# Shorter tail of the attention phase: the last head group's value product taken straight from the transposed probabilities, with the closing projections, stores and waits rearranged around it

A Trainium2 kernel in raw Bass, reviewed for correctness before it was run.

## The reference

~~~python
import numpy as np
import jax
import jax.numpy as jnp
def _softmax(x, axis=-1):
    return jax.nn.softmax(x, axis=axis)
def _gelu(x):
    return jax.nn.gelu(x, approximate=True)
def _silu(x):
    return jax.nn.silu(x)
def _sigmoid(x):
    return jax.nn.sigmoid(x)
def _layernorm(x, axis=-1, eps=1e-05):
    m = jnp.mean(x, axis=axis, keepdims=True)
    v = jnp.var(x, axis=axis, keepdims=True)
    return (x - m) / jnp.sqrt(v + eps)
def _scatter_add(tgt, idx, src, axis=0):
    return tgt.at[idx].add(src)
def _segment_sum(src, seg, n):
    return jax.ops.segment_sum(src, seg, n)
kernel_name = 'mk_xattn_seq_d1_seqx_r2_14dead'
def setup_inputs(seed: int=0):
    np.random.seed(seed)
    _w = jnp.asarray
    def _rec_inputs():
        import jax
        import jax.numpy as jnp
        _rk = jax.random.key(seed)
        x = -0.0001233 + 1 * jax.random.normal(jax.random.fold_in(_rk, 1), (32, 512, 640), jnp.float32)
        _lenS = 512 - jax.random.randint(jax.random.fold_in(_rk, 7), (32,), 0, max(1, 512 // 4) + 1, jnp.int32)
        _lenS2 = 77 - jax.random.randint(jax.random.fold_in(_rk, 8), (32,), 0, max(1, 77 // 4) + 1, jnp.int32)
        _ctx_2048P = jax.random.normal(jax.random.fold_in(_rk, 11), (32, 16, 1024), jnp.float32)
        _ctx_2048c = jax.random.dirichlet(jax.random.fold_in(_rk, 511), 0.3 * jnp.ones((16,), jnp.float32), (32, 77))
        _ctx_2048t = jnp.einsum('bsk,bkd->bsd', _ctx_2048c, _ctx_2048P)
        _ctx_2048t = _ctx_2048t * jax.lax.rsqrt(jnp.mean(jnp.square(_ctx_2048t)) + 1e-12) * 0.953939
        ctx_2048 = 0.00266749 + 0.998873 * (_ctx_2048t + 0.3 * jax.random.normal(jax.random.fold_in(_rk, 611), (32, 77, 1024), jnp.float32))
        return (x, ctx_2048)
    x, ctx_2048 = _rec_inputs()
    def _L0_xattn_setup():
        import jax, jax.numpy as jnp
        import numpy as np
        B, S, C = (2, 2048, 640)
        CA = 1024
        HEADS = 20
        HD = C // HEADS
        N_TXT, N_OBJ, N_OTH, N_IP = (77, 4, 4, 16)
        SCALE_OBJ = SCALE_OTH = SCALE_IP = 1.0
        RESCALE = 1.0
        def _heads(x):
            b, l, _ = x.shape
            return x.reshape(b, l, HEADS, HD).transpose(0, 2, 1, 3)
        def _merge(x):
            b, h, l, d = x.shape
            return x.transpose(0, 2, 1, 3).reshape(b, l, h * d)
        def _sdpa(q, k, v):
            scale = 1.0 / np.sqrt(HD).astype(np.float32)
            s = jnp.einsum('bhqd,bhkd->bhqk', q, k) * scale
            p = jax.nn.softmax(s, axis=-1)
            return jnp.einsum('bhqk,bhkd->bhqd', p, v)
        key = jax.random.key(seed)
        ks = jax.random.split(key, 16)
        g = lambda k, shp, fan: jax.random.normal(k, shp, jnp.float32) / np.sqrt(fan).astype(np.float32)
        return {'hidden_states': jax.random.normal(ks[0], (B, S, C), jnp.float32), 'encoder_hidden_states': jax.random.normal(ks[1], (B, N_TXT + N_OBJ + N_OTH + N_IP, CA), jnp.float32), 'to_q_w': g(ks[2], (C, C), C), 'to_k_w': g(ks[3], (CA, C), CA), 'to_v_w': g(ks[4], (CA, C), CA), 'to_k_object_w': g(ks[5], (CA, C), CA), 'to_v_object_w': g(ks[6], (CA, C), CA), 'to_k_others_w': g(ks[7], (CA, C), CA), 'to_v_others_w': g(ks[8], (CA, C), CA), 'to_k_ip_w': g(ks[9], (CA, C), CA), 'to_v_ip_w': g(ks[10], (CA, C), CA), 'to_out_w': g(ks[11], (C, C), C), 'to_out_b': jnp.zeros((C,), jnp.float32)}
    _L0_xattn_all = _L0_xattn_setup()
    _L0_xattn_in = {k: v for k, v in _L0_xattn_all.items() if k in ('to_q_w', 'to_k_w', 'to_v_w', 'to_k_object_w', 'to_v_object_w', 'to_k_others_w', 'to_v_others_w', 'to_k_ip_w', 'to_v_ip_w', 'to_out_w', 'to_out_b')}
    del _L0_xattn_all
    return {'x': x, 'ctx_2048': ctx_2048, 'L0_xattn_to_q_w': _L0_xattn_in['to_q_w'], 'L0_xattn_to_k_w': _L0_xattn_in['to_k_w'], 'L0_xattn_to_v_w': _L0_xattn_in['to_v_w'], 'L0_xattn_to_k_object_w': _L0_xattn_in['to_k_object_w'], 'L0_xattn_to_v_object_w': _L0_xattn_in['to_v_object_w'], 'L0_xattn_to_k_others_w': _L0_xattn_in['to_k_others_w'], 'L0_xattn_to_v_others_w': _L0_xattn_in['to_v_others_w'], 'L0_xattn_to_k_ip_w': _L0_xattn_in['to_k_ip_w'], 'L0_xattn_to_v_ip_w': _L0_xattn_in['to_v_ip_w'], 'L0_xattn_to_out_w': _L0_xattn_in['to_out_w'], 'L0_xattn_to_out_b': _L0_xattn_in['to_out_b']}
def reference(x, ctx_2048, L0_xattn_to_q_w, L0_xattn_to_k_w, L0_xattn_to_v_w, L0_xattn_to_k_object_w, L0_xattn_to_v_object_w, L0_xattn_to_k_others_w, L0_xattn_to_v_others_w, L0_xattn_to_k_ip_w, L0_xattn_to_v_ip_w, L0_xattn_to_out_w, L0_xattn_to_out_b):
    import jax
    import jax.numpy as jnp
    def _L0_xattn_ref(hidden_states, encoder_hidden_states, to_q_w, to_k_w, to_v_w, to_k_object_w, to_v_object_w, to_k_others_w, to_v_others_w, to_k_ip_w, to_v_ip_w, to_out_w, to_out_b):
        import jax, jax.numpy as jnp
        import numpy as np
        B, S, C = (2, 2048, 640)
        CA = 1024
        HEADS = 20
        HD = C // HEADS
        N_TXT, N_OBJ, N_OTH, N_IP = (77, 4, 4, 16)
        SCALE_OBJ = SCALE_OTH = SCALE_IP = 1.0
        RESCALE = 1.0
        def _heads(x):
            b, l, _ = x.shape
            return x.reshape(b, l, HEADS, HD).transpose(0, 2, 1, 3)
        def _merge(x):
            b, h, l, d = x.shape
            return x.transpose(0, 2, 1, 3).reshape(b, l, h * d)
        def _sdpa(q, k, v):
            scale = 1.0 / np.sqrt(HD).astype(np.float32)
            s = jnp.einsum('bhqd,bhkd->bhqk', q, k) * scale
            p = jax.nn.softmax(s, axis=-1)
            return jnp.einsum('bhqk,bhkd->bhqd', p, v)
        residual = hidden_states
        end = N_TXT
        ehs_txt = encoder_hidden_states[:, :end]
        ehs_obj = encoder_hidden_states[:, end:end + N_OBJ]
        ehs_oth = encoder_hidden_states[:, end + N_OBJ:end + N_OBJ + N_OTH]
        ehs_ip = encoder_hidden_states[:, end + N_OBJ + N_OTH:]
        q = _heads(hidden_states @ to_q_w)
        h_txt = _sdpa(q, _heads(ehs_txt @ to_k_w), _heads(ehs_txt @ to_v_w))
        h_obj = _sdpa(q, _heads(ehs_obj @ to_k_object_w), _heads(ehs_obj @ to_v_object_w))
        h_oth = _sdpa(q, _heads(ehs_oth @ to_k_others_w), _heads(ehs_oth @ to_v_others_w))
        h_ip = _sdpa(q, _heads(ehs_ip @ to_k_ip_w), _heads(ehs_ip @ to_v_ip_w))
        out = _merge(h_txt) + SCALE_OBJ * _merge(h_obj) + SCALE_OTH * _merge(h_oth) + SCALE_IP * _merge(h_ip)
        out = out @ to_out_w + to_out_b
        out = (out + residual) / RESCALE
        return out
    x = _L0_xattn_ref(x, ctx_2048, L0_xattn_to_q_w, L0_xattn_to_k_w, L0_xattn_to_v_w, L0_xattn_to_k_object_w, L0_xattn_to_v_object_w, L0_xattn_to_k_others_w, L0_xattn_to_v_others_w, L0_xattn_to_k_ip_w, L0_xattn_to_v_ip_w, L0_xattn_to_out_w, L0_xattn_to_out_b)
    return x
_drawn_inputs = setup_inputs
def setup_inputs(seed=0):
    import zlib
    import numpy as np
    out = dict(_drawn_inputs(seed))
    spreads = {'L0_xattn_to_out_b': (0.0, 0.1)}
    factors = {}
    for name, (base, spread) in spreads.items():
        noise = np.random.default_rng([zlib.crc32(name.encode()), seed]).standard_normal(out[name].shape)
        drawn = base * np.exp(spread * noise) if base else spread * noise
        out[name] = jnp.asarray(drawn.astype(out[name].dtype))
    for name, factor in factors.items():
        out[name] = (out[name] * factor).astype(out[name].dtype)
    return out
~~~

## The kernel before

This version passed the check below.

~~~python
import concourse.bass as bass
from concourse import mybir
from contextlib import ExitStack
F32, F32R = mybir.dt.float32, mybir.dt.float32r
ALU = mybir.AluOpType
ACT = mybir.ActivationFunctionType
AX = mybir.AxisListType
B, S, C = 32, 512, 640
N_TXT, CA = 77, 1024
HD = 32
P = 128
CC = C // P
KC = CA // P
QT = S // P
HG = P // HD
GK = HG * N_TXT
SQ = 32
KB = -(-N_TXT // SQ)
ROW = (HG - 1) * N_TXT + KB * SQ + 1
CQ = C // (P // SQ)
CK = CA // (P // SQ)
SCALE = HD ** -0.5
TOK = B * N_TXT
HALF = C // 2
DMA = 16
TB = 256
BLOCKS = -(-TOK // TB)
LAST = TOK - (BLOCKS - 1) * TB
WSLOTS = 8
BANKS = 8
OUTS = 4
CTILES = TB // P
def orders(*steps):
    return [[(word[0], int(word[1:] or 0)) for word in step.split()] for step in steps]
TENSOR = orders("S Q0 Q1 Q2 Q3 Q4 P3 V",
                "S Q0 Q1 Q2 Q3 Q4 P4 V",
                "S Q0 Q1 Q2 Q3 Q4 O0 V",
                "S Q0 Q1 Q2 Q3 Q4 O1 V",
                "S O2 Q0 Q1 Q2 Q3 Q4 V")
SCALAR = orders("S0 S1 S2 S3 D3 V",
                "S0 S1 S2 S3 V",
                "S0 S1 S2 S3 V",
                "S0 S1 S2 S3 E0 X0 X1 X2 X3 X4 V",
                "S0 S1 S2 S3 E1 E2 V")
VECTOR = orders("M W Z0 R0 Q R1 T0 Z1 R2 T1 R3 T2 Z2 T3 P3",
                "M W Z3 R0 Q R1 T0 Y0 R2 T1 R3 T2 Y1 T3 P4",
                "M W Z4 R0 Q R1 T0 Y2 R2 T1 R3 T2 Y3 T3 O0",
                "M W Y4 R0 Q R1 T0 R2 T1 R3 T2 T3 X0 X1 O1",
                "M X2 X3 X4 W R0 R1 T0 O2 R2 T1 Q R3 T2 T3")
POOL = orders(*["N0 N1 N2 N3"] * CC)
XT = 3
def tokens_of(j):
    return LAST if j == BLOCKS - 1 else TB
def cross_attention(nc, x, ctx, wq, wk, wv, wo, bias, out):
    k_scratch = nc.dram_tensor("k_scratch", (C, TOK), F32, kind="Internal").ap()
    v_scratch = nc.dram_tensor("v_scratch", (TOK, C), F32, kind="Internal").ap()
    p_scratch = nc.dram_tensor("p_scratch", (2, KB, P, HG * P), F32, kind="Internal").ap()
    with ExitStack() as stack:
        def sbuf(name, shape, dtype=F32):
            return stack.enter_context(nc.sbuf_tensor(name, shape, dtype))
        kept = {
            "x_raw": sbuf("x_raw", [P, 2, S // SQ, CQ]),
            "wq": sbuf("wq_split", [P, 2, CC, C], F32R),
            "wo": sbuf("wo_split", [P, 2, CC, C], F32R),
        }
        x_loaded = stack.enter_context(nc.semaphore("x_loaded"))
        x_v = x.rearrange("b (n q) (i c) -> b i q n c", q=SQ, i=P // SQ)
        out_v = out.rearrange("b (n q) (i c) -> b i q n c", q=SQ, i=P // SQ)
        project_context(nc, ctx, wq, wk, wv, wo, kept, k_scratch, v_scratch, x_v, x_loaded)
        attend(nc, x_v, bias, out_v, kept, k_scratch, v_scratch, p_scratch, x_loaded)
def project_context(nc, ctx, wq, wk, wv, wo, kept, k_scratch, v_scratch, x_v, x_loaded):
    with ExitStack() as stack:
        def sbuf(name, shape, dtype=F32):
            return stack.enter_context(nc.sbuf_tensor(name, shape, dtype))
        def sem(name):
            return stack.enter_context(nc.semaphore(name))
        I = P // SQ
        wq_s, wo_s = kept["wq"], kept["wo"]
        stage = kept["x_raw"][:, :, :, :].rearrange("p a n c -> p (a n c)").rearrange("p (w c) -> p w c", c=C)
        wk_s = sbuf("wk_split", [P, 2, KC, C], F32R)
        wv_s = sbuf("wv_split", [P, 2, KC, C], F32R)
        ctx_raw = sbuf("ctx_raw", [P, 2, TB // SQ, CK])
        ctx_turned = sbuf("ctx_turned", [P, 2, 2, TB])
        ctx_t = [sbuf(f"ctx_t{i}", [P, 2, KC, TB], F32R) for i in range(2)]
        kv_out = sbuf("kv_out", [P, OUTS, HALF])
        bank = [stack.enter_context(nc.psum_tensor(f"p1_bank{i}", [P, 512], F32)) for i in range(BANKS)]
        LOADS = ([(wk, k, 2) for k in range(0, KC, 2)] + [(wv, k, 2) for k in range(0, KC, 2)]
                 + [(wq, 0, 2), (wq, 2, 2), (wq, 4, 1)] + [(wo, 0, 2), (wo, 2, 2), (wo, 4, 1)])
        CHUNKS = [(load, dram, k0 + k) for load, (dram, k0, count) in enumerate(LOADS) for k in range(count)]
        WK, WV, WQ, WO = (range(a, b) for a, b in
                          ((0, KC), (KC, 2 * KC), (2 * KC, 2 * KC + CC), (2 * KC + CC, 2 * KC + 2 * CC)))
        SPLIT_INTO = [wk_s] * KC + [wv_s] * KC + [wq_s] * CC + [wo_s] * CC
        def staged(n):
            chunk = stage[:, n % WSLOTS, :]
            return chunk.rearrange("p (i k s) -> p k i s", i=I, s=SQ) if n in WO else chunk
        def split_part(n, part):
            chunk = SPLIT_INTO[n][:, part, CHUNKS[n][2], :]
            return chunk.rearrange("p (k i s) -> p k i s", i=I, s=SQ) if n in WO else chunk
        w_loaded = [sem(f"w_loaded{i}") for i in range(len(LOADS))]
        w_high, w_split = sem("w_high"), sem("w_split")
        first_loaded = [sem(f"first_loaded{i}") for i in range(2)]
        c_loaded = [sem(f"c_loaded{i}") for i in range(2)]
        t_turned, t_high, t_split = sem("t_turned"), sem("t_high"), sem("t_split")
        unit_done, unit_copied = sem("unit_done"), sem("unit_copied")
        unit_stored = [sem(f"unit_stored{i}") for i in range(OUTS)]
        ctx_v = ctx.rearrange("(n q) (i c) -> i q n c", q=SQ, i=I)
        TU = KC // 2
        VU = CTILES * 2
        def v_units(j):
            return [(t0, min(P, tokens_of(j) - t0), hf) for t0 in range(0, tokens_of(j), P) for hf in range(2)]
        def first_unit(kind, j):
            if j < 2:
                return CC * j if kind == "K" else 2 * CC + VU * j
            return (CC + VU) * j + (CC if kind == "V" else 0)
        block = stack.enter_context(nc.Block())
        @block.sync
        def _(sp):
            def load_block(j):
                if j >= 2:
                    sp.wait_ge(t_turned, TU * (j - 1))
                n0, n1 = j * TB // SQ, (j * TB + tokens_of(j)) // SQ
                for i in range(I):
                    sp.dma_start(ctx_raw[i * SQ:(i + 1) * SQ, j % 2, 0:n1 - n0, :], ctx_v[i][:, n0:n1, :])\
                      .then_inc(c_loaded[j % 2], DMA)
            def load_weights(which):
                for load in which:
                    dram, k0, count = LOADS[load]
                    n = CHUNKS.index((load, dram, k0))
                    if n + count > WSLOTS:
                        sp.wait_ge(w_split, n + count - WSLOTS)
                    w0 = n % WSLOTS
                    if dram is wo:
                        for w in range(count):
                            sp.dma_start(stage[:, (n + w) % WSLOTS, :], wo[(k0 + w) * P:(k0 + w + 1) * P, :])\
                              .then_inc(w_loaded[load], DMA)
                    else:
                        rows = dram.rearrange("(i k s) c -> i s k c", i=I, s=SQ)
                        for i in range(I):
                            sp.dma_start(stage[i * SQ:(i + 1) * SQ, w0:w0 + count, :], rows[i][:, k0:k0 + count, :])\
                              .then_inc(w_loaded[load], DMA)
            def load_first_half(half):
                c0 = half * CK // 2
                for i in range(I):
                    sp.dma_start(ctx_raw[i * SQ:(i + 1) * SQ, 0, :, c0:c0 + CK // 2],
                                 ctx_v[i][:, 0:TB // SQ, c0:c0 + CK // 2]).then_inc(first_loaded[half], DMA)
            load_first_half(0)
            load_weights(range(0, 2))
            load_first_half(1)
            load_weights(range(2, 4))
            load_block(1)
            load_weights(range(4, 8))
            load_block(2)
            load_weights(range(8, 11))
            load_block(3)
            load_weights(range(11, 14))
            load_block(4)
            sp.wait_ge(w_split, len(CHUNKS))
            for i in range(I):
                sp.dma_start(kept["x_raw"][i * SQ:(i + 1) * SQ, 0, :, :], x_v[0][i]).then_inc(x_loaded, DMA)
            for j in range(5, BLOCKS):
                load_block(j)
        @block.gpsimd
        def _(pool):
            def store_keys(j):
                tokens = tokens_of(j)
                for m in range(CC):
                    n = first_unit("K", j) + m
                    pool.wait_ge(unit_copied, n + 1)
                    pool.dma_start(k_scratch[m * P:(m + 1) * P, bass.ds(j * TB, tokens)],
                                   kv_out[:, n % OUTS, 0:tokens]).then_inc(unit_stored[n % OUTS], DMA)
            def store_values(j):
                for u, (t0, rows, hf) in enumerate(v_units(j)):
                    n = first_unit("V", j) + u
                    pool.wait_ge(unit_copied, n + 1)
                    pool.dma_start(v_scratch[bass.ds(j * TB + t0, rows), hf * HALF:(hf + 1) * HALF],
                                   kv_out[0:rows, n % OUTS, :]).then_inc(unit_stored[n % OUTS], DMA)
            store_keys(0)
            store_keys(1)
            store_values(0)
            store_values(1)
            for j in range(2, BLOCKS):
                store_keys(j)
                store_values(j)
            for i in range(OUTS):
                pool.wait_ge(unit_stored[i], DMA * len(range(i, (CC + VU) * BLOCKS, OUTS)))
        @block.scalar
        def _(act):
            def split_weights(which):
                for n in which:
                    load, dram, _ = CHUNKS[n]
                    act.wait_ge(w_loaded[load], DMA * (LOADS[load][2] if dram is wo else I))
                    nc.scalar.activation(split_part(n, 0), staged(n),
                                         ACT.Copy).then_inc(w_high, 1)
            def context_high(j, u):
                tokens = tokens_of(j)
                if j >= 2:
                    act.wait_ge(unit_done, first_unit("V", j - 2) + VU)
                act.wait_ge(t_turned, TU * j + u + 1)
                nc.scalar.activation(ctx_t[j % 2][:, 0, 2 * u:2 * u + 2, 0:tokens],
                                     ctx_turned[:, u % 2, :, 0:tokens], ACT.Copy).then_inc(t_high, 1)
            def keys_out(j, m):
                n, tokens = first_unit("K", j) + m, tokens_of(j)
                act.wait_ge(unit_done, n + 1)
                if n >= OUTS:
                    act.wait_ge(unit_stored[n % OUTS], DMA * (n // OUTS))
                nc.scalar.activation(kv_out[:, n % OUTS, 0:tokens], bank[n % BANKS][:, 0:tokens],
                                     ACT.Copy, scale=SCALE).then_inc(unit_copied, 1)
            def values_out(j):
                for u, (_, rows, _) in enumerate(v_units(j)):
                    n = first_unit("V", j) + u
                    act.wait_ge(unit_done, n + 1)
                    act.wait_ge(unit_stored[n % OUTS], DMA * (n // OUTS))
                    nc.scalar.activation(kv_out[0:rows, n % OUTS, :], bank[n % BANKS][0:rows, 0:HALF],
                                         ACT.Copy).then_inc(unit_copied, 1)
            for u in range(TU):
                context_high(0, u)
                split_weights(WK[2 * u:2 * u + 2])
            for u in range(TU):
                context_high(1, u)
            for m in range(CC - 1):
                keys_out(0, m)
            split_weights(WV[0:4])
            keys_out(0, CC - 1)
            split_weights(WV[4:8])
            for m in range(CC):
                keys_out(1, m)
            values_out(0)
            for u in range(TU):
                context_high(2, u)
            values_out(1)
            for j in range(2, BLOCKS):
                for m in range(CC):
                    keys_out(j, m)
                    if m < TU and j < BLOCKS - 1:
                        context_high(j + 1, m)
                    if j == 2:
                        split_weights(WQ[m:m + 1])
                    if j == 3:
                        split_weights(WO[m:m + 1])
                values_out(j)
        @block.vector
        def _(dve):
            def split_weights(which):
                for n in which:
                    dve.wait_ge(w_high, n + 1)
                    nc.vector.tensor_tensor(split_part(n, 1), staged(n), split_part(n, 0).bitcast(F32),
                                            ALU.subtract).then_inc(w_split, 1)
            def turn_context(j, u):
                n = tokens_of(j) // SQ
                if j == 0 and u % (TU // 2) == 0:
                    dve.wait_ge(first_loaded[u // (TU // 2)], DMA * I)
                if j > 0 and u == 0:
                    dve.wait_ge(c_loaded[j % 2], DMA * I * ((j + 1) // 2))
                if TU * j + u >= 2:
                    dve.wait_ge(t_split, TU * j + u - 1)
                blocks_in = ctx_raw[:, j % 2, 0:n, 2 * u * SQ:2 * (u + 1) * SQ]
                nc.vector.transpose(ctx_turned[:, u % 2, :, 0:n * SQ].rearrange("p k (n q) -> p k n q", q=SQ),
                                    blocks_in.rearrange("p n (k q) -> p k n q", q=SQ)).then_inc(t_turned, 1)
            def context_low(j, u):
                tokens = tokens_of(j)
                dve.wait_ge(t_high, TU * j + u + 1)
                nc.vector.tensor_tensor(ctx_t[j % 2][:, 1, 2 * u:2 * u + 2, 0:tokens],
                                        ctx_turned[:, u % 2, :, 0:tokens],
                                        ctx_t[j % 2][:, 0, 2 * u:2 * u + 2, 0:tokens].bitcast(F32),
                                        ALU.subtract).then_inc(t_split, 1)
            def next_context(j):
                turn_context(j, 0)
                for u in range(TU):
                    if u + 1 < TU:
                        turn_context(j, u + 1)
                    context_low(j, u)
            for u in range(TU):
                turn_context(0, u)
                context_low(0, u)
                split_weights(WK[2 * u:2 * u + 2])
            next_context(1)
            split_weights(WV)
            next_context(2)
            for j in range(2, BLOCKS):
                for m in range(CC):
                    if m < TU and j < BLOCKS - 1:
                        turn_context(j + 1, m)
                        context_low(j + 1, m)
                    if j == 2:
                        split_weights(WQ[m:m + 1])
                    if j == 3:
                        split_weights(WO[m:m + 1])
        @block.tensor
        def _(pe):
            PASSES = ((0, 0), (1, 0), (0, 1))
            def clear_bank(n):
                if n >= BANKS:
                    pe.wait_ge(unit_copied, n - BANKS + 1)
            def keys_part(j, m, k):
                tokens, n = tokens_of(j), first_unit("K", j) + m
                if k == 0:
                    clear_bank(n)
                if m == 0 and k % 2 == 0:
                    pe.wait_ge(t_split, TU * j + k // 2 + 1)
                for i, (a, b) in enumerate(PASSES):
                    last = nc.tensor.matmul(bank[n % BANKS][:, 0:tokens], wk_s[:, a, k, m * P:(m + 1) * P],
                                            ctx_t[j % 2][:, b, k, 0:tokens], start=k == 0 and i == 0,
                                            stop=k == KC - 1 and i == 2)
                if k == KC - 1:
                    last.then_inc(unit_done, 1)
            def keys(j):
                for m in range(CC):
                    for k in range(KC):
                        keys_part(j, m, k)
            def values(j):
                units = v_units(j)
                if j == 0:
                    pe.wait_ge(w_split, WV[-1] + 1)
                for u, (t0, rows, hf) in enumerate(units):
                    n = first_unit("V", j) + u
                    clear_bank(n)
                    for k in range(KC):
                        for i, (a, b) in enumerate(PASSES):
                            last = nc.tensor.matmul(bank[n % BANKS][0:rows, 0:HALF],
                                                    ctx_t[j % 2][:, a, k, t0:t0 + rows],
                                                    wv_s[:, b, k, hf * HALF:(hf + 1) * HALF],
                                                    start=k == 0 and i == 0, stop=k == KC - 1 and i == 2)
                    last.then_inc(unit_done, 1)
            for k in range(KC):
                pe.wait_ge(w_split, k + 1)
                for m in range(CC):
                    keys_part(0, m, k)
            keys(1)
            values(0)
            values(1)
            for j in range(2, BLOCKS):
                keys(j)
                values(j)
def attend(nc, x_v, bias, out_v, kept, k_scratch, v_scratch, p_scratch, x_loaded):
    with ExitStack() as stack:
        def sbuf(name, shape, dtype=F32):
            return stack.enter_context(nc.sbuf_tensor(name, shape, dtype))
        def sem(name):
            return stack.enter_context(nc.semaphore(name))
        x_raw, wq_s, wo_s = kept["x_raw"], kept["wq"], kept["wo"]
        x_blocks = x_raw[:, 0, :, :]
        x_turned = [x_raw[:, 1, :, :].rearrange("p n c -> p (n c)").rearrange("p (c s) -> p c s", s=S)]
        x_turned += [sbuf(f"x_turned{i}", [P, CC, S]) for i in range(1, XT)]
        out_blocks = sbuf("out_blocks", [P, S // SQ, CQ])
        x_t = sbuf("x_t", [P, 2, CC, S], F32R)
        o_t = [sbuf(f"o_t{i}", [P, 2, CC, S], F32R) for i in range(2)]
        q_t = [sbuf(f"q_t{i}", [P, S]) for i in range(2)]
        turned = [sbuf(f"turned{i}", [P, KB, HG, QT, SQ]) for i in range(2)]
        probs_t = [sbuf(f"probs_t{i}", [N_TXT, P // SQ, HG, P]) for i in range(2)]
        v_sb = sbuf("v_sb", [N_TXT, CC, P])
        probs = sbuf("probs", [P, QT, ROW])
        negmax = sbuf("negmax", [P, 2, QT, HG])
        sums = sbuf("sums", [P, 2, QT, HG])
        rsum = sbuf("rsum", [P, 2, QT, HG])
        k_sb = [sbuf(f"k_sb{i}", [P, CC, N_TXT]) for i in range(2)]
        bias_t = sbuf("bias_t", [P, CC])
        bank = [stack.enter_context(nc.psum_tensor(f"p2_bank{i}", [P, 512], F32)) for i in range(4)]
        s_bank = stack.enter_context(nc.psum_tensor("p2_scores", [P, HG, 512], F32))
        q_bank, pv_bank, fill_bank = bank[0], bank[1], bank[2:4]
        bias_loaded = sem("bias_loaded")
        k_loaded = [sem(f"k_loaded{i}") for i in range(2)]
        v_loaded = [sem(f"v_loaded{i}") for i in range(CC)]
        scores_clear, s_done, max_ready, exp_done = sem("scores_clear"), sem("s_done"), sem("max_ready"), sem("exp_done")
        rsum_ready, probs_ready = sem("rsum_ready"), sem("probs_ready")
        probs_zero, probs_turned, pv_done = sem("probs_zero"), sem("probs_turned"), sem("pv_done")
        probs_written = [sem(f"probs_written{i}") for i in range(2)]
        probs_read = [sem(f"probs_read{i}") for i in range(2)]
        q_done, q_ready = sem("q_done"), sem("q_ready")
        ot_high, ot_ready = sem("ot_high"), sem("ot_ready")
        xt_turned, xt_high, xt_ready = sem("xt_turned"), sem("xt_high"), sem("xt_ready")
        out_done, out_added, out_turned, out_stored = (sem("out_done"), sem("out_added"), sem("out_turned"),
                                                       sem("out_stored"))
        def heads_of(t):
            return probs[:, t, 0:GK].rearrange("p (h k) -> p h k", k=N_TXT)
        def tiles_of(columns):
            return columns.rearrange("p (t i q) -> p t i q", t=QT, q=SQ)
        def rows_of(columns):
            return columns.rearrange("p (i t q) -> p t i q", t=QT, q=SQ)
        def squares_of(t):
            whole = probs[:, t, :]
            return bass.AP(whole.tensor, whole.offset, [whole.ap[0], [N_TXT, HG], [SQ, KB], [1, SQ]])
        TILES = CC * QT
        def batches(body):
            for b in range(B):
                body(b, b % 2, min(b, 2), b == B - 1)
        def steps(order, b, parity, age, last):
            for g in range(CC):
                for kind, k in order[g]:
                    left_out = (kind == "O" and age == 0 or kind in "PZ" and age < 2 or kind in "XY" and last
                                or kind == "V" and age == 0 and g < 2 or kind == "W" and age == 0 and g < 3
                                or kind == "Q" and last and g == CC - 1)
                    if not left_out:
                        yield g, (parity + g) % 2, kind, k
        def before(b, g, parity, lag):
            return (b, g - lag, parity) if g >= lag else (b - 1, CC - lag + g, 1 - parity)
        def after(b, g):
            return (b, g + 1) if g < CC - 1 else (b + 1, 0)
        block = stack.enter_context(nc.Block())
        @block.sync
        def _(sp):
            def load_k(b, parity):
                sp.dma_start(k_sb[parity][:, :, :],
                             k_scratch[:, bass.ds(b * N_TXT, N_TXT)].rearrange("(g p) t -> p g t", p=P))\
                  .then_inc(k_loaded[parity], DMA)
            def load_v(b, g):
                sp.dma_start(v_sb[:, g, :], v_scratch[bass.ds(b * N_TXT, N_TXT), g * P:(g + 1) * P])\
                  .then_inc(v_loaded[g], DMA)
            def store_out(b, i):
                sp.wait_ge(out_turned, CC * (b + 1))
                sp.dma_start(out_v[b][i], out_blocks[i * SQ:(i + 1) * SQ, :, :]).then_inc(out_stored, DMA)
            def write_probs(n, slot):
                sp.wait_ge(probs_turned, QT * (n + 1))
                sp.dma_start(p_scratch[slot].rearrange("k p c -> p k c"),
                             turned[slot][:, :, :, :, :].rearrange("p k h t q -> p k (h t q)"))\
                  .then_inc(probs_written[slot], DMA)
            def read_probs(n, slot):
                sp.wait_ge(probs_written[slot], DMA // 2 * (n - slot) + DMA)
                for k in range(KB):
                    rows = min(SQ, N_TXT - k * SQ)
                    sp.dma_start(probs_t[slot][k * SQ:k * SQ + rows, :, :, :].rearrange("p i h c -> p i (h c)"),
                                 p_scratch[slot, k].rearrange("(i p) c -> p i c", p=SQ)[0:rows])\
                      .then_inc(probs_read[slot], DMA)
            for i in range(P // SQ):
                sp.dma_start(bias_t[i * SQ:(i + 1) * SQ, :], bias.rearrange("(i k s) -> i s k", i=P // SQ, s=SQ)[i],
                             allow_slow_non_contiguous=True)\
                  .then_inc(bias_loaded, DMA)
            load_k(0, 0)
            for g in range(CC):
                load_v(0, g)
            def body(b, parity, age, last):
                for g in range(CC):
                    n, slot = CC * b + g, (parity + g) % 2
                    if n > 2:
                        sp.wait_ge(pv_done, n - 2)
                        if n + 2 < CC * B:
                            load_v(*divmod(n + 2, CC))
                    if not (age == 0 and g == 0):
                        read_probs(n - 1, 1 - slot)
                    if g in (2, 3) and age > 1:
                        store_out(b - 2, 2 * g - 4)
                        store_out(b - 2, 2 * g - 3)
                    if g == 0 and not last:
                        if age > 0:
                            sp.wait_ge(s_done, CC * b)
                        load_k(b + 1, 1 - parity)
                    write_probs(n, slot)
            batches(body)
            sp.wait_ge(pv_done, CC * B - 2)
            read_probs(CC * B - 1, (CC * B - 1) % 2)
            for b in (B - 2, B - 1):
                for i in range(P // SQ):
                    store_out(b, i)
            sp.wait_ge(out_stored, DMA * (P // SQ) * B)
        @block.gpsimd
        def _(pool):
            nc.gpsimd.memset(probs[:, :, GK:ROW], 0.0).then_inc(probs_zero, 1)
            def normalise(b, g, slot, t):
                pool.wait_ge(rsum_ready, TILES * b + QT * g + t + 1)
                nc.gpsimd.tensor_tensor(heads_of(t), heads_of(t),
                                        rsum[:, slot, t, :].unsqueeze(2).to_broadcast([P, HG, N_TXT]),
                                        ALU.mult).then_inc(probs_ready, 1)
            def body(b, parity, age, last):
                for g, slot, kind, k in steps(POOL, b, parity, age, last):
                    normalise(b, g, slot, k)
            batches(body)
        @block.scalar
        def _(act):
            def load_x(b, i):
                act.wait_ge(xt_turned, CC * b)
                act.dma_start(x_blocks[i * SQ:(i + 1) * SQ, :, :], x_v[b][i]).then_inc(x_loaded, DMA)
            def exps(b, g, slot, t):
                if t == 0:
                    act.wait_ge(max_ready, CC * b + g + 1)
                if not (isinstance(b, int) and CC * b + g == 0):
                    act.wait_ge(probs_turned, TILES * b + QT * (g - 1) + t + 1)
                for h in range(HG):
                    last = nc.scalar.activation(heads_of(t)[:, h, :], s_bank[:, h, t * N_TXT:(t + 1) * N_TXT],
                                                ACT.Exp, bias=negmax[:, slot, t, h:h + 1],
                                                accum_out=sums[:, slot, t, h:h + 1])
                last.then_inc(exp_done, 1)
            def ot_high_part(b, g, parity):
                act.wait_ge(pv_done, CC * b + g + 1)
                nc.scalar.activation(o_t[parity][:, 0, g, :], pv_bank[:, :], ACT.Copy).then_inc(ot_high, 1)
            def xt_high_part(b, c):
                act.wait_ge(xt_turned, CC * b + c + 1)
                if not (isinstance(b, int) and b == 0):
                    act.wait_ge(q_done, CC * b)
                nc.scalar.activation(x_t[:, 0, c, :], x_turned[b % XT][:, c, :], ACT.Copy).then_inc(xt_high, 1)
            for c in range(CC):
                xt_high_part(0, c)
            for i in range(P // SQ):
                load_x(1, i)
            def body(b, parity, age, last):
                for g, slot, kind, k in steps(SCALAR, b, parity, age, last):
                    if kind == "S":
                        exps(b, g, slot, k)
                    elif kind == "V":
                        ot_high_part(*before(b, g, parity, 2))
                    elif kind == "X":
                        xt_high_part(b + 1, k)
                    elif kind == "D" and 0 < b < B - 1:
                        load_x(b + 1, k)
                    elif kind == "E" and b + 2 < B:
                        load_x(b + 2, k)
            batches(body)
            for g in (CC - 2, CC - 1):
                ot_high_part(B - 1, g, (B - 1) % 2)
        @block.vector
        def _(dve):
            def maxima(b, g, slot):
                dve.wait_ge(s_done, CC * b + g + 1)
                nc.vector.tensor_reduce(negmax[:, slot, :, :],
                                        s_bank[:, :, 0:QT * N_TXT].rearrange("p h (t k) -> p t h k", k=N_TXT),
                                        AX.X, ALU.max, negate=True).then_inc(max_ready, 1)
            def reciprocals(b, g, slot, t):
                dve.wait_ge(exp_done, TILES * b + QT * g + t + 1)
                nc.vector.reciprocal(rsum[:, slot, t, :], sums[:, slot, t, :]).then_inc(rsum_ready, 1)
            def turn_probs(b, g, slot, t):
                n = CC * b + g
                if isinstance(n, int) and n == 0 and t == 0:
                    dve.wait_ge(probs_zero, 1)
                dve.wait_ge(probs_ready, TILES * b + QT * g + t + 1)
                if t == 0 and not (isinstance(n, int) and n < 2):
                    dve.wait_ge(probs_written[slot], DMA // 2 * (n - slot))
                nc.vector.transpose(turned[slot][:, :, :, t, :].rearrange("p k h q -> p h k q"),
                                    squares_of(t)).then_inc(probs_turned, 1)
            def copy_q(n, slot):
                dve.wait_ge(q_done, n + 1)
                if not (isinstance(n, int) and n < 2):
                    dve.wait_ge(s_done, n - 1)
                nc.vector.tensor_copy(tiles_of(q_t[slot][:, :]), rows_of(q_bank[:, :])).then_inc(q_ready, 1)
            def ot_low_part(b, g, parity):
                dve.wait_ge(ot_high, CC * b + g + 1)
                nc.vector.tensor_tensor(o_t[parity][:, 1, g, :], pv_bank[:, :], o_t[parity][:, 0, g, :].bitcast(F32),
                                        ALU.subtract).then_inc(ot_ready, 1)
            def turn_x(b, c):
                if c == 0:
                    dve.wait_ge(x_loaded, DMA * (P // SQ) * (b + 1))
                nc.vector.transpose(x_turned[b % XT][:, c, :].rearrange("p (n q) -> p n q", q=SQ),
                                    x_blocks[:, :, c * SQ:(c + 1) * SQ]).then_inc(xt_turned, 1)
            def xt_low_part(b, c):
                dve.wait_ge(xt_high, CC * b + c + 1)
                nc.vector.tensor_tensor(x_t[:, 1, c, :], x_turned[b % XT][:, c, :], x_t[:, 0, c, :].bitcast(F32),
                                        ALU.subtract).then_inc(xt_ready, 1)
            def add_output(b, k):
                n = CC * b + k
                if n == 0:
                    dve.wait_ge(bias_loaded, DMA * (P // SQ))
                dve.wait_ge(out_done, n + 1)
                tile = x_turned[b % XT][:, k, :]
                nc.vector.scalar_tensor_tensor(tile, fill_bank[n % 2][:, :], bias_t[:, k:k + 1], tile,
                                               ALU.add, ALU.add).then_inc(out_added, 1)
            def turn_output(b, k):
                dve.wait_ge(out_added, CC * b + k + 1)
                if b > 0:
                    dve.wait_ge(out_stored, DMA * (P // SQ) * b)
                nc.vector.transpose(out_blocks[:, :, k * SQ:(k + 1) * SQ],
                                    x_turned[b % XT][:, k, :].rearrange("p (n q) -> p n q", q=SQ))\
                  .then_inc(out_turned, 1)
            for c in range(CC):
                turn_x(0, c)
            for c in range(CC):
                xt_low_part(0, c)
            copy_q(0, 0)
            def body(b, parity, age, last):
                for g, slot, kind, k in steps(VECTOR, b, parity, age, last):
                    if kind == "M":
                        maxima(b, g, slot)
                    elif kind == "R":
                        reciprocals(b, g, slot, k)
                    elif kind == "T":
                        turn_probs(b, g, slot, k)
                    elif kind == "W":
                        ot_low_part(*before(b, g, parity, 3))
                    elif kind == "Q":
                        copy_q(CC * b + g + 1, 1 - slot)
                    elif kind == "X":
                        xt_low_part(b + 1, k)
                    elif kind == "Y":
                        turn_x(b + 1, k)
                    elif kind == "O":
                        add_output(b - 1, k)
                    elif kind == "P":
                        add_output(b - 2, k)
                    elif kind == "Z":
                        turn_output(b - 2, k)
            batches(body)
            ot_low_part(B - 1, CC - 3, (B - 1) % 2)
            for k in range(3):
                turn_output(B - 2, k)
            add_output(B - 2, 3)
            turn_output(B - 2, 3)
            ot_low_part(B - 1, CC - 2, (B - 1) % 2)
            add_output(B - 2, 4)
            turn_output(B - 2, 4)
            ot_low_part(B - 1, CC - 1, (B - 1) % 2)
            for k in range(CC):
                add_output(B - 1, k)
                turn_output(B - 1, k)
        @block.tensor
        def _(pe):
            PASSES = ((0, 0), (1, 0), (0, 1))
            def project_q(b, g, c):
                if g == 0:
                    pe.wait_ge(xt_ready, CC * b + c + 1)
                if c == 0 and not (isinstance(b, int) and CC * b + g == 0):
                    pe.wait_ge(q_ready, CC * b + g)
                for i, (w, a) in enumerate(PASSES):
                    last = nc.tensor.matmul(q_bank[:, :], wq_s[:, w, c, g * P:(g + 1) * P], x_t[:, a, c, :],
                                            start=c == 0 and i == 0, stop=c == CC - 1 and i == 2)
                if c == CC - 1:
                    last.then_inc(q_done, 1)
            def scores(b, g, slot, parity):
                if g == 0:
                    pe.wait_ge(k_loaded[parity], DMA // 2 * (b - parity) + DMA)
                if not (isinstance(b, int) and CC * b + g == 0):
                    pe.wait_ge(exp_done, TILES * b + QT * g)
                pe.wait_ge(q_ready, CC * b + g + 1)
                pe.sem_inc(scores_clear, 1)
                for t in range(QT):
                    for h in range(HG):
                        rows = slice(h * HD, (h + 1) * HD)
                        last = nc.tensor.matmul(s_bank[:, h, t * N_TXT:(t + 1) * N_TXT],
                                                q_t[slot][rows, t * P:(t + 1) * P], k_sb[parity][rows, g, :],
                                                start=True, stop=True)
                last.then_inc(s_done, 1)
            def sum_values(b, g, slot):
                n = CC * b + g
                pe.wait_ge(v_loaded[g], DMA * (b + 1))
                if not (isinstance(b, int) and n == 0):
                    pe.wait_ge(ot_ready, n)
                pe.wait_ge(probs_read[slot], DMA * KB // 2 * (n - slot) + DMA * KB)
                for h in range(HG):
                    last = nc.tensor.matmul(pv_bank[h * HD:(h + 1) * HD, :], v_sb[:, g, h * HD:(h + 1) * HD],
                                            probs_t[slot][:, :, h, :], start=True, stop=True)
                last.then_inc(pv_done, 1)
            def project_out(b, k, parity):
                n = CC * b + k
                if n >= 2:
                    pe.wait_ge(out_added, n - 1)
                for c in range(CC):
                    if k == 0 and c in (0, CC - 1):
                        pe.wait_ge(ot_ready, CC * b + (CC - 1 if c == 0 else CC))
                    for i, (o, w) in enumerate(PASSES):
                        last = nc.tensor.matmul(fill_bank[n % 2][:, :], wo_s[:, w, c, k * P:(k + 1) * P],
                                                o_t[parity][:, o, c, :], start=c == 0 and i == 0,
                                                stop=c == CC - 1 and i == 2)
                last.then_inc(out_done, 1)
            for c in range(CC):
                project_q(0, 0, c)
            def body(b, parity, age, last):
                for g, slot, kind, k in steps(TENSOR, b, parity, age, last):
                    if kind == "S":
                        scores(b, g, slot, parity)
                    elif kind == "Q":
                        project_q(*after(b, g), k)
                    elif kind == "V":
                        sum_values(*before(b, g, parity, 2)[:2], slot)
                    elif kind == "O":
                        project_out(b - 1, k, 1 - parity)
                    elif kind == "P":
                        project_out(b - 2, k, parity)
            batches(body)
            sum_values(B - 1, CC - 2, (CC * B - 2) % 2)
            project_out(B - 2, 3, (B - 2) % 2)
            sum_values(B - 1, CC - 1, (CC * B - 1) % 2)
            project_out(B - 2, 4, (B - 2) % 2)
            for k in range(CC):
                project_out(B - 1, k, (B - 1) % 2)
_INS = ["x", "ctx_2048", "L0_xattn_to_q_w", "L0_xattn_to_k_w", "L0_xattn_to_v_w", "L0_xattn_to_out_w",
        "L0_xattn_to_out_b"]
def kernel(**inputs):
    import numpy as np
    import concourse.bacc as bacc
    from concourse.bass_utils import run_bass_kernel_spmd
    nc = bacc.Bacc("TRN2", target_bir_lowering=False, num_devices=1)
    arrays = {f"in_{n}": np.ascontiguousarray(inputs[n]) for n in _INS}
    arrays["in_ctx_2048"] = arrays["in_ctx_2048"].reshape(TOK, CA)
    x, ctx, wq, wk, wv, wo, bias = (
        nc.dram_tensor(f"in_{n}", arrays[f"in_{n}"].shape, F32, kind="ExternalInput").ap() for n in _INS)
    out = nc.dram_tensor("out", (B, S, C), F32, kind="ExternalOutput").ap()
    cross_attention(nc, x, ctx, wq, wk, wv, wo, bias, out)
    r = run_bass_kernel_spmd(nc, [arrays], core_ids=[0])
    return r.results[0]["out"]
~~~

## The change

The last head group of the last batch no longer sends its probabilities through `p_scratch` and back. Its values are preloaded into `v_end`, replicated into each 32-partition quadrant, so TensorE can multiply them directly against `turned` in 32×32 tiles and accumulate over the three key blocks in the now idle `s_bank`. The last two output projections of batch B-2 move ahead of the final value products to fill the wait. The final output stores are split between the SP and ACT queues.

~~~diff
--- before.py
+++ after.py
@@ -15,8 +15,9 @@
 HG = P // HD
 GK = HG * N_TXT
 SQ = 32
 KB = -(-N_TXT // SQ)
+REST = N_TXT - (KB - 1) * SQ
 ROW = (HG - 1) * N_TXT + KB * SQ + 1
 CQ = C // (P // SQ)
 CK = CA // (P // SQ)
 SCALE = HD ** -0.5
@@ -46,8 +47,9 @@
                 "M W Z3 R0 Q R1 T0 Y0 R2 T1 R3 T2 Y1 T3 P4",
                 "M W Z4 R0 Q R1 T0 Y2 R2 T1 R3 T2 Y3 T3 O0",
                 "M W Y4 R0 Q R1 T0 R2 T1 R3 T2 T3 X0 X1 O1",
                 "M X2 X3 X4 W R0 R1 T0 O2 R2 T1 Q R3 T2 T3")
+TENSOR_END = orders("S O2 V O3 O4")
 POOL = orders(*["N0 N1 N2 N3"] * CC)
 XT = 3
 def tokens_of(j):
     return LAST if j == BLOCKS - 1 else TB
@@ -352,13 +354,14 @@
         negmax = sbuf("negmax", [P, 2, QT, HG])
         sums = sbuf("sums", [P, 2, QT, HG])
         rsum = sbuf("rsum", [P, 2, QT, HG])
         k_sb = [sbuf(f"k_sb{i}", [P, CC, N_TXT]) for i in range(2)]
+        v_end = sbuf("v_end", [P, KB, P])
         bias_t = sbuf("bias_t", [P, CC])
         bank = [stack.enter_context(nc.psum_tensor(f"p2_bank{i}", [P, 512], F32)) for i in range(4)]
         s_bank = stack.enter_context(nc.psum_tensor("p2_scores", [P, HG, 512], F32))
         q_bank, pv_bank, fill_bank = bank[0], bank[1], bank[2:4]
-        bias_loaded = sem("bias_loaded")
+        bias_loaded, v_end_loaded = sem("bias_loaded"), sem("v_end_loaded")
         k_loaded = [sem(f"k_loaded{i}") for i in range(2)]
         v_loaded = [sem(f"v_loaded{i}") for i in range(CC)]
         scores_clear, s_done, max_ready, exp_done = sem("scores_clear"), sem("s_done"), sem("max_ready"), sem("exp_done")
         rsum_ready, probs_ready = sem("rsum_ready"), sem("probs_ready")
@@ -378,15 +381,17 @@
             return columns.rearrange("p (i t q) -> p t i q", t=QT, q=SQ)
         def squares_of(t):
             whole = probs[:, t, :]
             return bass.AP(whole.tensor, whole.offset, [whole.ap[0], [N_TXT, HG], [SQ, KB], [1, SQ]])
+        def end_columns(part):
+            return o_t[(B - 1) % 2][:, part, CC - 1, :].rearrange("p (i c) -> p i c", c=P)
         TILES = CC * QT
         def batches(body):
             for b in range(B):
                 body(b, b % 2, min(b, 2), b == B - 1)
         def steps(order, b, parity, age, last):
             for g in range(CC):
-                for kind, k in order[g]:
+                for kind, k in (TENSOR_END[0] if order is TENSOR and last and g == CC - 1 else order[g]):
                     left_out = (kind == "O" and age == 0 or kind in "PZ" and age < 2 or kind in "XY" and last
                                 or kind == "V" and age == 0 and g < 2 or kind == "W" and age == 0 and g < 3
                                 or kind == "Q" and last and g == CC - 1)
                     if not left_out:
@@ -426,8 +431,16 @@
                   .then_inc(bias_loaded, DMA)
             load_k(0, 0)
             for g in range(CC):
                 load_v(0, g)
+            heads = slice((CC - 1) * P, CC * P)
+            for i in range(P // SQ):
+                t0 = (B - 1) * N_TXT
+                sp.dma_start(v_end[i * SQ:(i + 1) * SQ, 0:KB - 1, :],
+                             v_scratch[t0:t0 + (KB - 1) * SQ, heads].rearrange("(k s) c -> s k c", s=SQ))\
+                  .then_inc(v_end_loaded, DMA)
+                sp.dma_start(v_end[i * SQ:i * SQ + REST, KB - 1, :],
+                             v_scratch[t0 + (KB - 1) * SQ:t0 + N_TXT, heads]).then_inc(v_end_loaded, DMA)
             def body(b, parity, age, last):
                 for g in range(CC):
                     n, slot = CC * b + g, (parity + g) % 2
                     if n > 2:
@@ -442,15 +455,15 @@
                     if g == 0 and not last:
                         if age > 0:
                             sp.wait_ge(s_done, CC * b)
                         load_k(b + 1, 1 - parity)
-                    write_probs(n, slot)
+                    if n < CC * B - 1:
+                        write_probs(n, slot)
             batches(body)
-            sp.wait_ge(pv_done, CC * B - 2)
-            read_probs(CC * B - 1, (CC * B - 1) % 2)
-            for b in (B - 2, B - 1):
-                for i in range(P // SQ):
-                    store_out(b, i)
+            for i in range(P // SQ):
+                store_out(B - 2, i)
+            for i in (0, 1):
+                store_out(B - 1, i)
             sp.wait_ge(out_stored, DMA * (P // SQ) * B)
         @block.gpsimd
         def _(pool):
             nc.gpsimd.memset(probs[:, :, GK:ROW], 0.0).then_inc(probs_zero, 1)
@@ -502,10 +515,14 @@
                         load_x(b + 1, k)
                     elif kind == "E" and b + 2 < B:
                         load_x(b + 2, k)
             batches(body)
-            for g in (CC - 2, CC - 1):
-                ot_high_part(B - 1, g, (B - 1) % 2)
+            ot_high_part(B - 1, CC - 2, (B - 1) % 2)
+            act.wait_ge(pv_done, CC * B)
+            nc.scalar.activation(end_columns(0), s_bank[:, :, 0:P], ACT.Copy).then_inc(ot_high, 1)
+            for i in (2, 3):
+                act.wait_ge(out_turned, CC * B)
+                act.dma_start(out_v[B - 1][i], out_blocks[i * SQ:(i + 1) * SQ, :, :]).then_inc(out_stored, DMA)
         @block.vector
         def _(dve):
             def maxima(b, g, slot):
                 dve.wait_ge(s_done, CC * b + g + 1)
@@ -588,13 +605,15 @@
             ot_low_part(B - 1, CC - 3, (B - 1) % 2)
             for k in range(3):
                 turn_output(B - 2, k)
             add_output(B - 2, 3)
+            add_output(B - 2, 4)
             turn_output(B - 2, 3)
             ot_low_part(B - 1, CC - 2, (B - 1) % 2)
-            add_output(B - 2, 4)
+            dve.wait_ge(ot_high, CC * B)
+            nc.vector.tensor_tensor(end_columns(1), s_bank[:, :, 0:P], end_columns(0).bitcast(F32),
+                                    ALU.subtract).then_inc(ot_ready, 1)
             turn_output(B - 2, 4)
-            ot_low_part(B - 1, CC - 1, (B - 1) % 2)
             for k in range(CC):
                 add_output(B - 1, k)
                 turn_output(B - 1, k)
         @block.tensor
@@ -661,11 +680,20 @@
                     elif kind == "P":
                         project_out(b - 2, k, parity)
             batches(body)
             sum_values(B - 1, CC - 2, (CC * B - 2) % 2)
-            project_out(B - 2, 3, (B - 2) % 2)
-            sum_values(B - 1, CC - 1, (CC * B - 1) % 2)
-            project_out(B - 2, 4, (B - 2) % 2)
+            pe.wait_ge(v_end_loaded, DMA * 2 * (P // SQ))
+            pe.wait_ge(probs_turned, TILES * B)
+            pe.sem_inc(scores_clear, 1)
+            for k in range(KB):
+                for h in range(HG):
+                    for i in range(P // SQ):
+                        rows = slice(i * SQ, i * SQ + (SQ if k < KB - 1 else REST))
+                        last = nc.tensor.matmul(s_bank[h * HD:(h + 1) * HD, i, 0:P],
+                                                v_end[rows, k, h * HD:(h + 1) * HD],
+                                                turned[(CC * B - 1) % 2][rows, k, h, :, :],
+                                                start=k == 0, stop=k == KB - 1)
+            last.then_inc(pv_done, 1)
             for k in range(CC):
                 project_out(B - 1, k, (B - 1) % 2)
 _INS = ["x", "ctx_2048", "L0_xattn_to_q_w", "L0_xattn_to_k_w", "L0_xattn_to_v_w", "L0_xattn_to_out_w",
         "L0_xattn_to_out_b"]
~~~

## The check

The check is the build for the chip, then a run in the instruction-level simulator with its race detector on. The run must end, and the outputs must be finite and agree with the reference within bounds. The ways it can end:

A. it passes
B. a data race: two accesses to the same memory (SBUF, PSUM or DRAM) that nothing orders, a PSUM bank conflict among them
C. a semaphore race: a wait that different increments can meet, or an increment or clear that is not ordered with a wait and can change what the wait sees
D. deadlock or hang: instructions wait on each other for ever, whether the build finds the cycle, the simulator stops, or the run times out
E. NaN or inf turns up in an output or on the way
F. wrong values: finite, but they differ from the reference by more than the check allows
G. a read of memory that was never written or still holds another tile's data, or an access out of bounds
H. the build refuses the kernel: no space, an operand or instruction that the hardware rules do not allow, or a check of the builder such as low-precision accumulation
I. the chip stops the program with an error

## The review, before the run

**Layout.** The DVE transpose leaves `turned[i*32+s, k, h, t, q]` holding key `k*32+s` for query column `i*128+t*32+q`. `v_end[i*32+s, k, :]` holds value row `t0+k*32+s`, columns 512:640. Each product contracts quadrant `i` and writes partitions `h*32..`, bank `i`, columns 0:128. `end_columns` reads this as `(i c)`, the order the scratch path gave. `t0+77 = 2464 = TOK`, so the load stays in bounds.

**Uninitialised reads.** Rows 13..31 of `v_end[:, 2, :]` are never written in any quadrant. The matmul takes only `REST` = 13 rows at k = 2, which also skips the next head's columns in `turned`.

**PSUM accumulation, the least trusted place.** Sixteen groups are open at once because `k` is the outer loop. Each has its own bank `i` × quadrant `h`. The Trainium skill's PSUM page says a first matmul clears bits over one bank and only the quadrants it writes, so no group clears another. Row tile `i` always goes to bank `i`, so two row tiles never meet in a bank. A simulator clearing whole banks would give wrong values.

**`s_bank` reuse.** PE waits `probs_turned >= TILES * B` = 640. The final transposes follow `probs_ready`, `rsum_ready` and `exp_done`, so the last exps and maxima have finished reading. ACT reads the new sums after `pv_done` 160. DVE reads after `ot_high` 160, so the two readers do not share a bank at once. Later projections write only `fill_bank`.

**`turned[1]`.** Unit 159 has slot 1. Its transpose waits `probs_written[1]` at 8·158 = 1264 = 79·16, exactly the writes of units 1..157. The dropped write is not counted. `read_probs(158, 0)` needs 1280 = 80·16, and slot 0 still gets 80 writes.

**Counts.**
- `v_end_loaded`: 8 DMAs × 16 = 128, and the wait is 128.
- `pv_done`: 159 `sum_values` plus one is 160.
- `ot_high` and `ot_ready` reach 160. `project_out(B-1, 0)` waits 159, then 160 at c = 4.
- `out_stored`: the final wait of 2048 needs every store from both queues. The 1984 wait precedes the B-1 stores, which wait `out_turned` 160.

**Deadlock.** PE ends with S(159), O2, V(157), O3, O4, V(158), the last product, then B-1's projections.
- O3 (n = 153) needs `out_added` 152, and O4 needs 153. DVE gives these at O1 and O2 inside the loop.
- DVE does `ot_low` 157, then adds 153 and 154, then `ot_low` 158. V(158) needs `ot_ready` 158, already given.
- SP waits for `out_turned` 155 only after issuing `read_probs(158)`, so no cycle closes.

**`fill_bank`.** Unit 154 reuses bank 0 after add 152. Unit 155 reuses bank 1 after add 153.

**`o_t[1]`.** The last write to group 4 follows `pv_done` 160, later on PE than the B-3 projections that read that tile.

**Left-over DMA.** `load_v` still fetches unit 159 into `v_sb`, and nothing waits for that final `v_loaded[4]` increment. It is issued after `pv_done` 155, so it is ordered after the last read of that slice and the last wait on that semaphore (496). It is wasted traffic; only a check on unawaited increments or an end-of-scope clear could object.

**Build.** Attention SBUF is about 209.4 KB per partition including `v_end`'s 1536 bytes. The first phase already needs 211,968 bytes and builds. PSUM stays at eight banks. Row and column starts of 96 were already used separately. A 2-D output with a 3-D moving operand was already accepted in `sum_values`. DVE already read `s_bank` across banks; ACT now does too.

**Numerics.** Products remain fp32, and the sum is only regrouped into three key blocks.

Chances: A 83%, B 4%, C 4%, D 2%, E 1%, F 2%, G 1%, H 3%, I 0%.

Forecast: A

## The result

The version failed with a semaphore race.

~~~text
SemaphoreRace: The program ends on core 0 but no engine of the core is ordered after these semaphore increments. Wait for each on core 0 before the program ends (a plain Pool drain also waits for Pool's own DMAs):
  semaphore $138 v_loaded4: SP (I-4879) (incremented it to 512)
~~~

## The repair

A later version passed the same check. Against the failing version:

~~~diff
--- before.py
+++ after.py
@@ -445,7 +445,7 @@
                     n, slot = CC * b + g, (parity + g) % 2
                     if n > 2:
                         sp.wait_ge(pv_done, n - 2)
-                        if n + 2 < CC * B:
+                        if n + 2 < CC * B - 1:
                             load_v(*divmod(n + 2, CC))
                     if not (age == 0 and g == 0):
                         read_probs(n - 1, 1 - slot)
~~~

## Why

The change takes the final value product off the scratch path but leaves in place the load that fed it. A DMA then increments a semaphore that nothing waits for to that value.

The values of unit n = CC * b + g are loaded by `load_v(b, g)`, which ends in `.then_inc(v_loaded[g], DMA)`. The only wait on that semaphore is in `sum_values`: `pe.wait_ge(v_loaded[g], DMA * (b + 1))`. Each load into slot g is therefore acknowledged by one `sum_values` call for the same unit.

**Increments on `v_loaded[4]`.** The opening loop loads unit 4, which gives 16. In the body, `if n > 2:` and `if n + 2 < CC * B:` admit n = 3 to 157, so units 5 to 159 are loaded. Group 4 occurs at units 9, 14, up to 159, which is 31 loads. The total is 32 loads and a final value of 32 × 16 = 512.

**Waits on `v_loaded[4]`.** Before the change, `sum_values(B - 1, CC - 1, (CC * B - 1) % 2)` waited for 16 × 32 = 512. The change deletes that call. Its replacement reads `v_end` and waits on `v_end_loaded`. The last remaining wait on `v_loaded[4]` is `sum_values(30, 4)`, at 16 × 31 = 496.

The 32nd load is issued at n = 157, after `pv_done` reaches 155, and raises the semaphore to 512. No engine ever waits for 512. The tool says this: "semaphore $138 v_loaded4: SP (I-4879) (incremented it to 512)". The value identifies the load of unit 159.

SP's own later waits do not help. It goes on to wait for `out_stored` at 2048, but that semaphore counts other DMAs. The Trainium skill's DMA page says completion is not FIFO per issuing engine, so one DMA's full count is not in general proof of another's.

An unawaited semaphore alone is not the complaint. `scores_clear` is only incremented by PE in its own stream and never waited on, and the version before passed with it. The message asks for an engine ordered after the increment. A likely reading is that PE is ordered after its own `sem_inc`, while a DMA's completion increment is ordered with nobody until someone waits.

**The repair.** It changes one line, to `if n + 2 < CC * B - 1:`. The body now loads units 5 to 158. `v_loaded[4]` receives 31 loads and ends at 496, which `sum_values(30, 4)` waits for. The other four groups are unaffected: their last units, 155 to 158, are still loaded and still waited for at 512.

This is a cure, not a silencing. The dead transfer no longer exists, and nothing read its data. Adding a wait for 512 before the end should also satisfy the message, but would keep a useless load (not run).

Since this one line is the whole difference and the repaired version passed, the rest of the change needed no mending to pass this check: `v_end`, the products into `s_bank`, `TENSOR_END`, the skipped `write_probs` and the stores moved to ACT.

The evidence does not show whether any store or load would really be outstanding at the end of a run. The message concerns the missing order, not an observed late arrival.

## On a chip

Wrong output from this fault is unlikely: by the code, nothing reads `v_sb[:, 4, :]` after unit 154, and the load waits for that read through `pv_done`. No wait on its own semaphore orders the end of the program after the transfer. Each increment is a write strongly ordered behind its SDMA engine's earlier writes, so SP's later stores, awaited through `out_stored`, may cover the load in practice; if they did not, what a late increment would do to whatever runs next is not shown. This rests on the code and on the skill's DMA page about completion order; no chip run is shown.

## The review in hindsight

The review found the cause and then chose another letter. Its paragraph on the left-over DMA says that `load_v` "still fetches unit 159 into `v_sb`, and nothing waits for that final `v_loaded[4]` increment". Its numbers were right too: a last wait of 496, and an issue after `pv_done` 155.

The step that went wrong is the verdict: "It is wasted traffic; only a check on unawaited increments or an end-of-scope clear could object." It showed that the slice was safe from overwriting and took that as enough. It named a check that could object but did not follow it to the end of the program, although the run has a race detector on and ending C speaks of an increment not ordered with a wait, and it gave C only 4%.

The code gave a warning. In the version before, DMA semaphores are waited for to their final values: `v_loaded[4]` at 512, the `unit_stored` loop at the end of the first phase, and `sp.wait_ge(out_stored, DMA * (P // SQ) * B)` at the close. The change removed one such wait and kept its increment. Comparing the final value, 512, with the largest wait, 496, was the whole test, and the review had both sides in hand. The suspicion was left open rather than closed by a line of code.

## What to carry to other kernels

When a change removes or reroutes a consumer, look for its producer: a prefetch loop that runs ahead may still issue the load nobody takes. For each DMA semaphore, compare its final value over all trips with the largest value any engine waits for. If the first is greater and nothing else orders an engine after the last increment, expect this checker to reject the kernel at program end even when the data is dead; its message names one other way to order the end, a plain Pool drain for Pool's own DMAs. Do not count on a wait on another DMA's semaphore to stand in for the missing one: here the wait on `out_stored` did not satisfy the checker, and completion is not FIFO per issuing engine.
